# A change to a kernel

A Trainium2 kernel in Tile for eight cores. Each change is traced through the code before it is run; then its result is given, and at the end why.

## The inputs

From the reference program:

~~~python
kernel_name = 'mk_seq_preln_d1_jaxref_r8_8ba3ef'
~~~

The reference program's inputs, by name, type and shape, before any split over the cores:

~~~text
L0_attn_x: bfloat16 [4, 1024, 128]
L0_attn_Wq: bfloat16 [128, 128]
L0_attn_bq: bfloat16 [128]
L0_attn_Wk: bfloat16 [128, 128]
L0_attn_bk: bfloat16 [128]
L0_attn_Wv: bfloat16 [128, 128]
L0_attn_bv: bfloat16 [128]
L0_attn_Wo: bfloat16 [128, 128]
L0_attn_bo: bfloat16 [128]
L0_ffn_Wg: bfloat16 [128, 8]
L0_ffn_Ws1: bfloat16 [128, 256]
L0_ffn_Ws3: bfloat16 [128, 256]
L0_ffn_Ws2: bfloat16 [256, 128]
L0_ffn_We1: bfloat16 [8, 128, 256]
L0_ffn_We3: bfloat16 [8, 128, 256]
L0_ffn_We2: bfloat16 [8, 256, 128]
~~~

## The kernel

This version passes the check below.

~~~python
from contextlib import ExitStack
import ml_dtypes
import numpy as np
from concourse import bass, mybir
BF = mybir.dt.bfloat16
FH = mybir.dt.float16
F32 = mybir.dt.float32
ACT = mybir.ActivationFunctionType
ALU = mybir.AluOpType
ENG = mybir.EngineType
EPS = 1e-5
H, NS = 16, 4
SCALE = 1.0 / float(np.sqrt(8.0))
def input_shard_spec():
    return {"L0_attn_x": (("core_a", "core_b"), None, None)}
def kernel(tc, ins, outs):
    nc = tc.nc
    out = outs[0]
    x = ins["L0_attn_x"]
    par = nc.gpsimd.partition_id() & 1
    par_pe = {}
    k = np.arange(128)[:, None]
    i = np.arange(64)[None, :]
    masks = np.stack([np.where(k <= 2 * i + p, 1.0, 0.0) for p in range(2)], 0).astype(ml_dtypes.bfloat16)
    mask_d = nc.inline_tensor(masks, name="causal_masks")
    hm = np.zeros((128, H, 128), np.float16)
    for h in range(H):
        hm[8 * h : 8 * h + 8, h, :] = 1.0
    hm_d = nc.inline_tensor(hm, name="head_masks")
    eyes = np.stack([np.eye(128, dtype=ml_dtypes.bfloat16).view(np.float16), np.eye(128, dtype=np.float16)], 1)
    id_d = nc.inline_tensor(eyes, name="idents_bf_fh")
    with ExitStack() as st:
        cp = st.enter_context(tc.sbuf_pool(name="const", bufs=1))
        wk = st.enter_context(tc.sbuf_pool(name="work", bufs=2))
        pp = st.enter_context(tc.sbuf_pool(name="probs", bufs=10))
        sm = st.enter_context(tc.sbuf_pool(name="small", bufs=4))
        psS = st.enter_context(tc.psum_pool(name="psS", bufs=3))
        psA = st.enter_context(tc.psum_pool(name="psA", bufs=1))
        tl = st.enter_context(tc.sbuf_pool(name="tail", bufs=8))
        x4 = st.enter_context(tc.sbuf_pool(name="x2", bufs=NS))
        x_sb = cp.tile([128, 8, 128], BF, name="x_sb")
        xv = x[0].rearrange("(s p) d -> p s d", p=128)
        idents = cp.tile([128, 2, 128], FH, name="idents")
        ident, idh = idents[:, 0, :].bitcast(BF), idents[:, 1, :]
        wraw = cp.tile([128, 4, 128], BF, name="wraw")
        bqk = cp.tile([128, 2], BF, name="bqk")
        hmask = cp.tile([128, H, 128], FH, name="hmask")
        bvo = cp.tile([128, 2, 128], BF, name="bvo")
        cmask = cp.tile([128, 64], BF, name="cmask")
        xq = cp.tile([128, NS, 128], BF, name="xq")
        wg = cp.tile([128, 8], BF, name="wg")
        w1 = cp.tile([128, 9, 256], BF, name="w1")
        w3 = cp.tile([128, 9, 256], BF, name="w3")
        w2 = cp.tile([128, 9, 2, 128], BF, name="w2")
        def attn_in(nm):
            return ins["L0_attn_" + nm]
        def ffn_in(nm):
            return ins["L0_ffn_" + nm]
        nc.sync.dma_start(out=x_sb[:, 0:2, :], in_=xv[:, 0:2, :])
        nc.scalar.dma_start(out=idents[:], in_=id_d[:, :, :])
        nc.sync.dma_start(out=wraw[:, 0, :], in_=attn_in("Wq")[:, :])
        nc.scalar.dma_start(out=wraw[:, 1, :], in_=attn_in("Wk")[:, :])
        nc.sync.dma_start(out=x_sb[:, 2:4, :], in_=xv[:, 2:4, :])
        nc.sync.dma_start(out=bqk[:, 0:1], in_=attn_in("bq")[:, None])
        nc.sync.dma_start(out=hmask[:, 0:8, :], in_=hm_d[:, 0:8, :])
        nc.sync.dma_start(out=bqk[:, 1:2], in_=attn_in("bk")[:, None])
        nc.sync.dma_start(out=hmask[:, 8:16, :], in_=hm_d[:, 8:16, :])
        nc.sync.dma_start(out=wraw[:, 2, :], in_=attn_in("Wv")[:, :])
        nc.sync.dma_start(out=bvo[:, 0, :], in_=attn_in("bv")[None, :].to_broadcast([128, 128]))
        nc.sync.dma_start(out=x_sb[:, 4:8, :], in_=xv[:, 4:8, :])
        nc.sync.dma_start(out=wraw[:, 3, :], in_=attn_in("Wo")[:, :])
        nc.sync.dma_start(out=bvo[:, 1, :], in_=attn_in("bo")[None, :].to_broadcast([128, 128]))
        nc.sync.dma_start(out=wg[:], in_=ffn_in("Wg")[:, :])
        nc.sync.dma_start(out=w1[:, 8, :], in_=ffn_in("Ws1")[:, :])
        nc.sync.dma_start(out=w3[:, 8, :], in_=ffn_in("Ws3")[:, :])
        nc.sync.dma_start(out=w2[:, 8], in_=ffn_in("Ws2").rearrange("(c f) d -> f c d", f=128))
        nc.sync.dma_start(out=w1[:, 0:8, :], in_=ffn_in("We1").rearrange("e d f -> d e f"))
        nc.sync.dma_start(out=w3[:, 0:8, :], in_=ffn_in("We3").rearrange("e d f -> d e f"))
        for c in range(2):
            nc.sync.dma_start(out=w2[:, 0:8, c, :], in_=ffn_in("We2").rearrange("e (c f) d -> c f e d", f=128)[c])
        nhalf = cp.tile([128, 8], F32, name="nhalf")
        inv_e = cp.tile([128, 8], F32, name="inv_e")
        aall = cp.tile([128, NS, H, 8], FH, name="aall")
        vaug = cp.tile([128, 8, H, 9], BF, name="vaug")
        bqkf = cp.tile([128, 2], F32, name="bqkf")
        wT = cp.tile([128, 3, 128], BF, name="wT")
        woT = cp.tile([128, 128], FH, name="woT")
        epst = cp.tile([128, 1], F32, name="epst")
        xn = cp.tile([128, 8, 128], FH, name="xn")
        xT = cp.tile([128, 8, 128], FH, name="xT")
        kT = cp.tile([128, 8, 128], FH, name="kT")
        qm = [cp.tile([128, H, 128], FH, name=f"qm{j}") for j in range(NS)]
        mv = cp.tile([128, 8, 2], F32, name="mv")
        rstd = cp.tile([128, 8], F32, name="rstd")
        xb = cp.tile([128, NS, 128], F32, name="xb")
        osb = [cp.tile([128, 128], BF, name=f"osb{j}") for j in range(NS)]
        every = [cp.tile([128, 8, 128], BF, name=f"every{j}") for j in range(NS)]
        xTq = xT[:].rearrange("p s t -> p (s t)").rearrange("p (j i t) -> p j i t", j=NS, t=2)
        sched = ExitStack()
        sched.enter_context(tc.manual_schedule(engines={ENG.PE, ENG.Activation, ENG.DVE, ENG.Pool}))
        qs = {}
        def bn(src, mvt):
            stt = sm.tile([128, 6], F32, name="bnst")
            nc.vector.bn_stats(stt[:], src)
            nc.vector.bn_aggr(mvt, stt[:])
        sts = {}
        def p_stats1(j):
            sts[j] = sm.tile([128, 2, 6], F32, name="bnst2")
            for n in range(2):
                nc.vector.bn_stats(sts[j][:, n, :], x_sb[:, 2 * j + n, :])
        def p_stats2(j):
            for n in range(2):
                nc.vector.bn_aggr(mv[:, 2 * j + n, :], sts[j][:, n, :])
        def p_stats(j):
            p_stats1(j)
            p_stats2(j)
        def p_rstd_pool(j):
            sl = slice(2 * j, 2 * j + 2)
            ve = sm.tile([128, 2], F32, name="ve")
            nc.vector.tensor_scalar_add(ve[:], mv[:, sl, 1], EPS)
            nc.gpsimd.tensor_tensor(rstd[:, sl], ve[:], nhalf[:, 0:2], ALU.pow)
        def p_xn(j, eng):
            for s in (2 * j, 2 * j + 1):
                eng.tensor_scalar(xn[:, s, :], x_sb[:, s, :], mv[:, s, 0:1], rstd[:, s : s + 1], ALU.subtract, ALU.mult)
        def p_slot():
            return psA.tile([128, 512], F32, tag="misc", name="pro")
        def p_xT_mm(j, slot=None):
            pt = (p_slot() if slot is None else slot)[:, 0:128].bitcast(FH).rearrange("p (s t) -> p s t", s=2)
            for s in (2 * j, 2 * j + 1):
                nc.tensor.transpose(pt[:, s - 2 * j, :], xn[:, s, :], idh)
            return pt
        def p_xT_cp(j, pt):
            nc.vector.tensor_copy(xT[:, 2 * j : 2 * j + 2, :], pt)
        def p_qk_mm(j, slot=None):
            pk = (p_slot() if slot is None else slot)
            nc.tensor.matmul(pk[:, 0:128], wT[:, 0, :], xTq[:, j, :, bass.ds(par_pe[0], 1)], start=True, stop=True)
            nc.tensor.matmul(pk[:, 256:512], wT[:, 1, :], xT[:, 2 * j : 2 * j + 2, :], start=True, stop=True)
            return pk
        def p_qk_cp(j, pk):
            q = wk.tile([128, 128], FH, name="q")
            qs[j] = q
            nc.vector.tensor_scalar_add(q[:], pk[:, 0:128], bqkf[:, 0:1])
        def p_kT(j, pk, eng):
            kp = pk[:, 256:512].rearrange("p (s t) -> p s t", s=2)
            kt = kT[:, 2 * j : 2 * j + 2, :]
            if eng is nc.scalar:
                nc.scalar.activation(kt, kp, ACT.Identity, bias=bqkf[:, 1:2])
            else:
                eng.tensor_scalar_add(kt, kp, bqkf[:, 1:2])
        def p_qm(j, eng, h0, n):
            eng.tensor_tensor(qm[j][:, h0 : h0 + n, :], qs[j][:].unsqueeze(1).to_broadcast([128, n, 128]), hmask[:, h0 : h0 + n, :], ALU.mult)
        def p_v_mm(j, slot=None):
            pv_ = (p_slot() if slot is None else slot)[:, 256:512].rearrange("p (s t) -> p s t", s=2)
            for s in (2 * j, 2 * j + 1):
                nc.tensor.matmul(pv_[:, s - 2 * j, :], xT[:, s, :], wT[:, 2, :], start=True, stop=True)
            return pv_
        def p_v_cp(j, pv_):
            for s in (2 * j, 2 * j + 1):
                nc.vector.tensor_tensor(
                    vaug[:, s, :, 0:8],
                    pv_[:, s - 2 * j, :].rearrange("p (h d) -> p h d", h=H),
                    bvo[:, 0, :].rearrange("p (h d) -> p h d", h=H),
                    ALU.add,
                )
        def p_wT_mm(n, slot=None):
            pw = (p_slot() if slot is None else slot)[:, 128:192].bitcast(BF)
            nc.tensor.transpose(pw, wraw[:, n, :], ident)
            return pw
        def p_wT_cp(n, pw):
            nc.vector.tensor_copy(woT[:] if n == 3 else wT[:, n, :], pw)
        units = []
        for j in range(NS):
            order = [2 * j, 2 * j + 1] + list(range(2 * j))
            for kb in order:
                if kb == 2 * j + 1:
                    units.append((j, kb, list(range(16)), 64))
                else:
                    units.append((j, kb, list(range(8)), 0))
                    units.append((j, kb, list(range(8, 16)), 0))
        n_u = len(units)
        s_tiles, p_tiles, pv_t = {}, {}, {}
        last_of = {j: max(u for u in range(n_u) if units[u][0] == j) for j in range(NS)}
        pv_left = {j: sum(len(un[2]) for un in units if un[0] == j) for j in range(NS)}
        pv_first = {j: True for j in range(NS)}
        def e_qk(u):
            j, kb, heads, c0 = units[u]
            n = len(heads)
            s = psS.tile([128, 1024], F32, tag="S", name="S")
            s_tiles[u] = s
            for g in range(2):
                hs = heads[g * n // 2 : (g + 1) * n // 2]
                nc.tensor.matmul(
                    s[:, 512 * g : 512 * (g + 1)], kT[:, kb, :], qm[j][:, hs[0] : hs[-1] + 1, c0:128], start=True, stop=True
                )
        def e_exp(u):
            j, kb, heads, c0 = units[u]
            n, w = len(heads), 128 - c0
            p = pp.tile([128, n, w], BF, tag="P", name="P")
            p_tiles[u] = p
            nc.scalar.activation(p[:], s_tiles.pop(u)[:].rearrange("p (h q) -> p h q", h=n), ACT.Exp, scale=SCALE)
            if kb >= 2 * j:
                for g in range(0, n, 8):
                    ph = p[:, g : g + 8, 0:64]
                    nc.gpsimd.tensor_tensor(ph, ph, cmask[:].unsqueeze(1).to_broadcast([128, 8, 64]), ALU.mult)
        def e_pv(u):
            j, kb, heads, c0 = units[u]
            if j not in pv_t:
                pv_t[j] = psA.tile([128, H, 9], F32, tag="pv", name="pv")
            p = p_tiles.pop(u)
            for a, h in enumerate(heads):
                pv_left[j] -= 1
                nc.tensor.matmul(
                    pv_t[j][c0:128, h, :], p[:, a, :], vaug[:, kb, h, :], start=pv_first[j], stop=pv_left[j] == 0, skip_group_check=True
                )
                pv_first[j] = False
        x1s, x2Ts, ys = {}, {}, {}
        def normalise(j):
            pv = pv_t[j]
            rl = sm.tile([128, H], F32, name="rl")
            return [
                lambda: nc.vector.reciprocal(rl[:], pv[:, :, 8]),
                lambda: nc.vector.tensor_tensor(aall[:, j], pv[:, :, 0:8], rl[:].unsqueeze(2).to_broadcast([128, H, 8]), ALU.mult),
            ]
        gates, wlast, scaled_Ts = {}, [], []
        def e_gate(key):
            gates[key][0] -= 1
            if gates[key][0]:
                return
            _, pg, ex = gates.pop(key)
            nc.scalar.activation(ex[:], pg[:, :, 0:2], ACT.Exp, scale=-1.0)
        def g_slot_post(js, tag, last):
            n, j0 = len(js), js[0]
            def bank(shape, dt, name):
                return psA.tile(shape, dt, tag=tag, name=name)
            def small(shape, name):
                return sm.tile(shape, F32, name=name + str(n))
            yield []
            pt = bank([128, n, 128], FH, "pat")
            for i in range(n):
                nc.tensor.transpose(pt[:, i, :], aall[:, j0 + i].rearrange("p h d -> p (h d)"), idh)
            yield None
            aT = wk.tile([128, n, 128], FH, name=f"aT{n}")
            yield [lambda: nc.vector.tensor_copy(aT[:], pt[:])]
            po = bank([128, n, 128], F32, "po")
            for i in range(n):
                nc.tensor.matmul(po[:, i, :], aT[:, i, :], woT[:], start=True, stop=True)
            yield None
            x1 = tl.tile([128, n, 128], F32, name=f"x1_{n}")
            mv2 = small([128, n, 2], "mv2")
            stt = small([128, n, 6], "bnst")
            ve = small([128, n], "ve2")
            for i in range(n):
                x1s[j0 + i] = x1[:, i, :]
            yield (
                [lambda: nc.vector.tensor_tensor(x1[:], po[:], xb[:, j0 : j0 + n, :], ALU.add)]
                + [lambda i=i: nc.vector.bn_stats(stt[:, i, :], x1[:, i, :]) for i in range(n)]
                + [lambda i=i: nc.vector.bn_aggr(mv2[:, i, :], stt[:, i, :]) for i in range(n)]
                + [lambda: nc.vector.tensor_scalar_add(ve[:], mv2[:, :, 1], EPS)]
            )
            r2 = small([128, n], "r2")
            nc.gpsimd.tensor_tensor(r2[:], ve[:], nhalf[:, 0:n], ALU.pow)
            yield None
            if not last:
                yield []
                yield None
            xn2 = wk.tile([128, n, 128], FH, name=f"xn2_{n}")
            yield [
                lambda i=i: nc.vector.tensor_scalar(
                    xn2[:, i, :], x1[:, i, :], mv2[:, i, 0:1], r2[:, i : i + 1], ALU.subtract, ALU.mult
                )
                for i in range(n)
            ]
            pt2 = bank([128, n, 128], FH, "pt2")
            for i in range(n):
                nc.tensor.transpose(pt2[:, i, :], xn2[:, i, :], idh)
            yield None
            x2T = x4.tile([128, n, 9, 128], FH, name=f"x2T{n}")
            for i in range(n):
                x2Ts[j0 + i] = x2T[:, i]
            yield [lambda: nc.vector.tensor_copy(x2T[:, :, 8, :], pt2[:])]
            pg = bank([128, n, 8], F32, "pg")
            for i in range(n):
                nc.tensor.matmul(pg[:, i, :], x2T[:, i, 8, :], wg[:], start=True, stop=True)
            yield None
            ex = small([128, n, 2], "ex")
            m8 = small([128, n, 8], "m8")
            mt = small([128, n, 8], "mt")
            rest = small([128, n, 8], "rest")
            keep = small([128, n, 8], "keep")
            k0 = small([128, n, 8], "k0")
            k1 = small([128, n, 8], "k1")
            den = small([128, n], "den")
            rden = small([128, n], "rden")
            wgt = sm.tile([128, n, 8], F32 if last else FH, name=f"wgt{n}")
            lg = small([128, n, 8], "lg")
            def wide(t, c):
                return t[:, :, c : c + 1].to_broadcast([128, n, 8])
            first = [lambda: nc.vector.tensor_copy(lg[:], pg[:])]
            first += [lambda i=i: nc.vector.max(m8[:, i, :], lg[:, i, :]) for i in range(n)]
            if last:
                first.append(lambda: nc.gpsimd.tensor_tensor(ex[:, 0], inv_e[:, 0:2], m8[:, 0, 0:2], ALU.pow))
            else:
                gates[tag] = [2, m8, ex]
            first += [lambda: nc.vector.memset(mt[:, :, 2:8], 3.0e38), lambda: nc.vector.tensor_copy(mt[:, :, 0:2], m8[:, :, 0:2])]
            first += [lambda i=i: nc.vector.match_replace(rest[:, i, :], mt[:, i, :], lg[:, i, :], -3.0e38) for i in range(n)]
            first += [
                lambda: nc.vector.tensor_tensor(keep[:], lg[:], rest[:], ALU.is_gt),
                lambda: nc.vector.tensor_tensor(k0[:], lg[:], wide(m8, 0), ALU.is_equal),
                lambda: nc.vector.tensor_tensor(k0[:], k0[:], keep[:], ALU.mult),
                lambda: nc.vector.tensor_tensor(k1[:], keep[:], k0[:], ALU.subtract),
            ]
            yield first
            yield None
            if not last:
                yield []
                yield None
            ops = [
                lambda: nc.vector.tensor_scalar(ex[:], ex[:], 1.0e37, 1.0, ALU.min, ALU.add),
                lambda: nc.vector.tensor_tensor(den[:], ex[:, :, 0], ex[:, :, 1], ALU.add),
                *([lambda: nc.vector.tensor_scalar_mul(den[:], den[:], 3.0)] if last else []),
                lambda: nc.vector.tensor_tensor(k0[:], k0[:], wide(ex, 1), ALU.mult),
                lambda: nc.vector.tensor_tensor(k1[:], k1[:], wide(ex, 0), ALU.mult),
                lambda: nc.vector.reciprocal(rden[:], den[:]),
                lambda: nc.vector.tensor_tensor(k0[:], k0[:], k1[:], ALU.add),
                lambda: nc.vector.tensor_tensor(wgt[:], k0[:], rden[:].unsqueeze(2).to_broadcast([128, n, 8]), ALU.mult),
            ]
            if last:
                wlast.append(wgt)
                yield ops
                yield None
                return
            xs = [wk.tile([128, 8, 128], FH, name=f"xs{i}") for i in range(n)]
            def scaled(i, c, eng):
                es = slice(4 * c, 4 * c + 4)
                eng.tensor_tensor(
                    xs[i][:, es, :],
                    xn2[:, i, :].unsqueeze(1).to_broadcast([128, 4, 128]),
                    wgt[:, i, es].unsqueeze(2).to_broadcast([128, 4, 128]),
                    ALU.mult,
                )
            def half(i, c, pt3):
                nc.vector.tensor_copy(x2T[:, i, 4 * c : 4 * c + 4, :], pt3[:, 4 * c : 4 * c + 4, :])
            def scaled_T(i):
                pt3 = bank([128, 8, 128], FH, "pt3")
                for e in range(8):
                    nc.tensor.transpose(pt3[:, e, :], xs[i][:, e, :], idh)
                return [lambda c=c: half(i, c, pt3) for c in range(2)]
            yield ops
            yield None
            yield [lambda c=c: scaled(0, c, nc.vector) for c in range(2)] + [
                lambda i=i, c=c: scaled(i, c, nc.gpsimd) for i in range(1, n) for c in range(2)
            ]
            scaled_Ts.extend(lambda i=i: scaled_T(i) for i in range(n))
            yield None
        def mm_h(o, j, e):
            for f in range(2):
                nc.tensor.matmul(o[:, f, :], w1[:, e, 128 * f : 128 * f + 128], x2Ts[j][:, 8, :], start=True, stop=True)
        def mm_g(o, j, e):
            for f in range(2):
                nc.tensor.matmul(o[:, f, :], w3[:, e, 128 * f : 128 * f + 128], x2Ts[j][:, 8 if j == NS - 1 else e, :], start=True, stop=True)
        pairs = [(j, 8) for j in range(NS - 1)] + [(j, e) for j in range(NS - 2) for e in range(8)]
        pairs += [(NS - 1, 8)] + [(NS - 1, e) for e in range(8)] + [(NS - 2, e) for e in range(8)]
        jobs = [pairs[i : i + 2] for i in range(0, len(pairs), 2)]
        j_tiles, j_silu, j_prod = {}, {}, {}
        def f_hg(k):
            s = psS.tile([128, 2, 2, 2, 128], F32, tag="S", name="hgw")
            j_tiles[k] = s
            for n, (j, e) in enumerate(jobs[k]):
                mm_h(s[:, 0, n], j, e)
            for n, (j, e) in enumerate(jobs[k]):
                mm_g(s[:, 1, n], j, e)
        def f_silu(k):
            a = tl.tile([128, 2, 2, 128], BF, tag="tsilu", name="tsilu")
            j_silu[k] = a
            nc.scalar.activation(a[:], j_tiles[k][:, 0], ACT.Silu)
        def f_prod(k):
            b = tl.tile([128, 2, 2, 128], BF, tag="tprod", name="tprod")
            j_prod[k] = b
            if k in on_pool:
                gs = tl.tile([128, 2, 2, 128], BF, tag="tgate", name="tgate")
                nc.scalar.copy(gs[:], j_tiles.pop(k)[:, 1])
                nc.gpsimd.tensor_tensor(b[:], gs[:], j_silu.pop(k)[:], ALU.mult)
            else:
                nc.vector.tensor_tensor(b[:], j_tiles.pop(k)[:, 1], j_silu.pop(k)[:], ALU.mult)
        def y_at(j, e):
            if j < NS - 1 or e == 8:
                if "all" not in y_t:
                    y_t["all"] = psA.tile([128, NS, 128], F32, tag="misc", name="yall")
                return "all", y_t["all"][:, j, :]
            key = e // 4
            if key not in y_t:
                y_t[key] = psA.tile([128, 4, 128], F32, tag="pv", name="ylast")
            return key, y_t[key][:, e % 4, :]
        def f_y(k):
            b = j_prod.pop(k)
            for n, (j, e) in enumerate(jobs[k]):
                key, dst = y_at(j, e)
                y_left[key] -= 1
                for f in range(2):
                    nc.tensor.matmul(
                        dst,
                        b[:, n, f, :],
                        w2[:, e, f, :],
                        start=key not in y_open,
                        stop=f == 1 and not y_left[key],
                        skip_group_check=True,
                    )
                    y_open.add(key)
        acc = {}
        def f_out(k):
            for j, e in jobs[k]:
                if j < NS - 1 and e == 7:
                    nc.vector.scalar_tensor_tensor(osb[j][:], y_t["all"][:, j, :], 1.0 / 3.0, x1s[j], ALU.mult, ALU.add)
                    send(j)
                elif j == NS - 1:
                    src = y_at(j, e)[1]
                    prev = x1s[j] if e == 8 else acc[0][:]
                    sc = 1.0 / 3.0 if e == 8 else wlast[0][:, 0, e : e + 1]
                    if e == 7:
                        dst = osb[j]
                    else:
                        dst = tl.tile([128, 128], F32, tag="acc", name="acc")
                    acc[0] = dst
                    nc.vector.scalar_tensor_tensor(dst[:], src, sc, prev, ALU.mult, ALU.add)
                    if e == 7:
                        send(j)
        y_t, y_open = {}, set()
        y_left = {"all": sum(j < NS - 1 or e == 8 for j, e in pairs), 0: 4, 1: 4}
        on_pool = {4, 6, 8, 10, 12, 14}
        def stage(name, queue):
            r = pe_phase(name, queue)
            if state[name] == "dve" and queue:
                r = pe_phase(name, queue)
            return r
        def phase2():
            while posts:
                for op in stage("posts", posts):
                    op()
                for key in list(gates):
                    e_gate(key)
            for dl, v in sorted(pend_pv):
                e_pv(v)
                if v == n_u - 2:
                    for op in scaled_Ts.pop(0)():
                        op()
            f_hg(1)
            tail = [g_slot_post([NS - 1], "pv", True)]
            state["tail"] = "dve"
            n_j = len(jobs)
            for op in normalise(NS - 1):
                op()
            done_y = 0
            k = 0
            while done_y < n_j:
                for _ in range(2):
                    lag = 4 if done_y in on_pool and k < n_j else 3
                    if not scaled_Ts and done_y < n_j and done_y <= k - lag:
                        f_y(done_y)
                        f_out(done_y)
                        done_y += 1
                chain = []
                if 2 <= k < n_j:
                    f_hg(k)
                if k in (0, 2):
                    chain = scaled_Ts.pop(0)()
                chain3 = stage("tail", tail)
                if k < n_j:
                    f_silu(k)
                for op in chain3 + chain:
                    op()
                if k < n_j:
                    f_prod(k)
                k += 1
        ov = out.rearrange("b (j p t) d -> j p b t d", j=NS, t=2)
        def send(j):
            inc = cc.remote_dma_broadcast_einops(every[j][:], osb[j][:], remote_sem=cc.sems[j], repeat="R p f -> S p R f")
            cc.wait_inc(cc.sems[j], inc, acquire=[every[j][:]])
            nc.sync.dma_start(out=ov[j], in_=every[j][:].rearrange("p (b t) d -> p b t d", t=2))
        cc = st.enter_context(tc.collective(replica_groups=[list(range(8))], shared_outs=[e[:] for e in every], sems=NS))
        warm = cp.tile([128, 512], FH, name="warm")
        nc.vector.memset(warm[:], 0.0)
        nc.vector.memset(epst[:], EPS)
        nc.gpsimd.memset(nhalf[:], -0.5)
        nc.gpsimd.memset(inv_e[:], float(np.exp(-1.0)))
        nc.gpsimd.dma_start(out=cmask[:], in_=mask_d[bass.ds(par, 1), :, :].rearrange("o k i -> (o k) i"))
        nc.gpsimd.tensor_copy(bqkf[:], bqk[:])
        wps = psA.tile([128, 512], F32, tag="pv", name="wps")
        def warm_up(n, w=512):
            for _ in range(n):
                nc.tensor.matmul(wps[:, 0:w], warm[:, 0:128], warm[:, 0:w], start=True, stop=True)
        warm_up(4)
        par_pe[0] = nc.tensor.partition_id() & 1
        p_stats(0)
        sd = sm.tile([128, 2], F32, name="sd")
        nc.scalar.activation(sd[:], mv[:, 0:2, 1], ACT.Sqrt, bias=epst[:])
        nc.vector.reciprocal(rstd[:, 0:2], sd[:])
        pw = psS.tile([128, 2, 128], BF, tag="S", name="pwqk")
        for n in range(2):
            nc.tensor.transpose(pw[:, n, :], wraw[:, n, :], ident)
        warm_up(3, 128)
        nc.scalar.copy(wT[:, 0:2, :], pw[:])
        nc.scalar.preload_act_table(ACT.Exp)
        p_xn(0, nc.vector)
        pt = p_xT_mm(0)
        warm_up(4, 128)
        p_xT_cp(0, pt)
        p_stats1(1)
        p_stats2(1)
        p_rstd_pool(1)
        nc.gpsimd.memset(vaug[:, :, :, 8:9], 1.0)
        nc.gpsimd.dma_start(
            out=xq[:], in_=x[0].rearrange("(j p t) d -> p j t d", p=128, t=2)[:, :, bass.ds(par, 1), :].rearrange("p j t d -> p j (t d)")
        )
        pk = p_qk_mm(0)
        warm_up(7, 128)
        p_qk_cp(0, pk)
        p_kT(0, pk, nc.scalar)
        p_qm(0, nc.vector, 0, 4)
        p_qm(0, nc.vector, 4, 4)
        e_qk(0)
        p_xn(1, nc.vector)
        pt = p_xT_mm(1)
        p_qm(0, nc.vector, 8, 8)
        e_qk(1)
        p_xT_cp(1, pt)
        pk1 = p_qk_mm(1)
        p_stats(2)
        p_rstd_pool(2)
        p_qk_cp(1, pk1)
        p_qm(1, nc.vector, 0, 4)
        p_qm(1, nc.vector, 4, 4)
        def g_prologue():
            yield []
            yield None
            yield [lambda: p_qm(1, nc.vector, 8, 8)]
            pw = p_wT_mm(2)
            yield None
            yield [lambda: p_wT_cp(2, pw), lambda: p_xn(2, nc.vector)]
            pvp0 = p_v_mm(0)
            yield None
            yield [lambda: p_v_cp(0, pvp0)]
            slot = p_slot()
            pt2 = p_xT_mm(2, slot)
            pvp1 = p_v_mm(1, slot)
            yield None
            yield [lambda: p_xT_cp(2, pt2), lambda: p_v_cp(1, pvp1)]
            pk2 = p_qk_mm(2)
            yield None
            yield [lambda: p_qk_cp(2, pk2), lambda: p_kT(2, pk2, nc.vector), lambda: p_stats1(3)]
            pw = p_wT_mm(3)
            yield None
            yield [lambda: p_qm(2, nc.vector, 0, 4), lambda: p_qm(2, nc.vector, 4, 4), lambda: p_stats2(3), lambda: p_rstd_pool(3)]
            yield None
            yield [lambda: p_wT_cp(3, pw), lambda: p_qm(2, nc.vector, 8, 8)]
            pvp2 = p_v_mm(2)
            yield None
            yield [lambda: p_v_cp(2, pvp2), lambda: p_xn(3, nc.vector)]
            pt3 = p_xT_mm(3)
            yield None
            yield [lambda: p_xT_cp(3, pt3)]
            pk3 = p_qk_mm(3)
            yield None
            yield [lambda: p_qk_cp(3, pk3), lambda: p_kT(3, pk3, nc.vector)]
            pvp3 = p_v_mm(3)
            yield None
            yield [lambda: p_qm(3, nc.vector, 0, 4), lambda: p_qm(3, nc.vector, 4, 4)]
            yield None
            nc.gpsimd.tensor_tensor(xb[:], xq[:], bvo[:, 1, :].unsqueeze(1).to_broadcast([128, NS, 128]), ALU.add)
            yield [lambda: p_v_cp(3, pvp3), lambda: p_qm(3, nc.vector, 8, 8)]
            yield None
        def resume(queue):
            while queue:
                r = next(queue[0], "end")
                if r != "end":
                    return r
                queue.pop(0)
            return None
        def weave(streams):
            streams = [list(x) for x in streams if x]
            while streams:
                for x in streams:
                    x.pop(0)()
                streams = [x for x in streams if x]
        pros, posts = [g_prologue()], []
        pend_pv, fin = [], []
        state = {"pros": "dve", "posts": "dve"}
        def pe_phase(name, queue):
            if state[name] == "pe" and queue:
                resume(queue)
                state[name] = "dve"
                return []
            if queue:
                r = resume(queue)
                if queue:
                    state[name] = "pe"
                return r or []
            return []
        for u in range(n_u):
            e_exp(u)
            if u == 1:
                p_kT(1, pk1, nc.scalar)
            for key in list(gates):
                e_gate(key)
            if u + 2 < n_u:
                e_qk(u + 2)
            streams = [normalise(j) for j in fin]
            if NS - 2 in fin:
                posts.append(g_slot_post(list(range(NS - 1)), "misc", False))
            fin = []
            post_ops = pe_phase("posts", posts)
            if state["posts"] == "dve" and posts:
                post_ops = pe_phase("posts", posts)
            pro_ops = pe_phase("pros", pros)
            if state["pros"] == "dve" and pros:
                pro_ops = pe_phase("pros", pros)
            weave([[f for x in streams for f in x]])
            weave([pro_ops])
            weave([post_ops])
            fresh = any(w >= 0 and units[w][0] != units[u][0] for w in (u - 1, u - 2))
            pend_pv.append((u + (4 if fresh else 3 if u < 3 else 2), u))
            for dl, v in sorted(pend_pv):
                if dl <= u:
                    e_pv(v)
                    pend_pv.remove((dl, v))
                    if pv_left[units[v][0]] == 0 and units[v][0] < NS - 1:
                        fin.append(units[v][0])
            if u == n_u - 2:
                f_hg(0)
        nc.scalar.preload_act_table_set("silu_and_others")
        phase2()
        sched.close()
~~~

## The check

Each version is built for the chip and then run in the instruction-level simulator with its race detector on. The run must end, and the outputs must be finite and agree with the reference within bounds. A version can fail by a data race, a semaphore race, a deadlock, NaN or inf, wrong values, a read of memory that it has not written, or a refusal by the build. The simulator fills memory that was never written with NaN and refuses most reads of bytes that still belong to an earlier tile. Tile gives a tile its slot at its first write; tiles of one tag take their slots in the order in which the code first writes them, while other ready work may be reordered; a deadlock over slots is found when the kernel is built. The race detector takes semaphore waits and drains, with what follows from them, as order. Queue order serves between TensorE's matmuls and transposes, except in the row-tile case below; on another engine it does not order a compute instruction's write after an earlier compute instruction's read, whatever the distance. It also counts as data races, when nothing orders them, two engines on one PSUM bank and 32-partition quadrant, reads included; two matmuls from different row tiles of one tiling mode into one bank and quadrant; and two Pool instructions in which different Q7 cores both read or both write the same 16 partitions, the cores being counted from each operand's start partition. A wait on an engine's compute instruction covers its earlier compute instructions. Most reads of SBUF or PSUM bytes last written under another tensor's name are refused, padding included.

## Change 1, to the kernel above

~~~diff
--- before.py
+++ after.py
@@ -10,6 +10,7 @@
 ENG = mybir.EngineType
 EPS = 1e-5
 H, NS = 16, 4
+POST_U = 17
 SCALE = 1.0 / float(np.sqrt(8.0))
 def input_shard_spec():
     return {"L0_attn_x": (("core_a", "core_b"), None, None)}
@@ -221,7 +222,7 @@
                 lambda: nc.vector.reciprocal(rl[:], pv[:, :, 8]),
                 lambda: nc.vector.tensor_tensor(aall[:, j], pv[:, :, 0:8], rl[:].unsqueeze(2).to_broadcast([128, H, 8]), ALU.mult),
             ]
-        gates, wlast, scaled_Ts = {}, [], []
+        gates, wlast = {}, []
         def e_gate(key):
             gates[key][0] -= 1
             if gates[key][0]:
@@ -233,19 +234,19 @@
             def bank(shape, dt, name):
                 return psA.tile(shape, dt, tag=tag, name=name)
             def small(shape, name):
-                return sm.tile(shape, F32, name=name + str(n))
+                return sm.tile(shape, F32, name=name + str(j0))
             yield []
             pt = bank([128, n, 128], FH, "pat")
             for i in range(n):
                 nc.tensor.transpose(pt[:, i, :], aall[:, j0 + i].rearrange("p h d -> p (h d)"), idh)
             yield None
-            aT = wk.tile([128, n, 128], FH, name=f"aT{n}")
+            aT = wk.tile([128, n, 128], FH, name=f"aT{j0}")
             yield [lambda: nc.vector.tensor_copy(aT[:], pt[:])]
             po = bank([128, n, 128], F32, "po")
             for i in range(n):
                 nc.tensor.matmul(po[:, i, :], aT[:, i, :], woT[:], start=True, stop=True)
             yield None
-            x1 = tl.tile([128, n, 128], F32, name=f"x1_{n}")
+            x1 = tl.tile([128, n, 128], F32, name=f"x1_{j0}")
             mv2 = small([128, n, 2], "mv2")
             stt = small([128, n, 6], "bnst")
             ve = small([128, n], "ve2")
@@ -263,7 +264,7 @@
             if not last:
                 yield []
                 yield None
-            xn2 = wk.tile([128, n, 128], FH, name=f"xn2_{n}")
+            xn2 = wk.tile([128, n, 128], FH, name=f"xn2_{j0}")
             yield [
                 lambda i=i: nc.vector.tensor_scalar(
                     xn2[:, i, :], x1[:, i, :], mv2[:, i, 0:1], r2[:, i : i + 1], ALU.subtract, ALU.mult
@@ -274,7 +275,7 @@
             for i in range(n):
                 nc.tensor.transpose(pt2[:, i, :], xn2[:, i, :], idh)
             yield None
-            x2T = x4.tile([128, n, 9, 128], FH, name=f"x2T{n}")
+            x2T = x4.tile([128, n, 9, 128], FH, name=f"x2T{j0}")
             for i in range(n):
                 x2Ts[j0 + i] = x2T[:, i]
             yield [lambda: nc.vector.tensor_copy(x2T[:, :, 8, :], pt2[:])]
@@ -291,7 +292,7 @@
             k1 = small([128, n, 8], "k1")
             den = small([128, n], "den")
             rden = small([128, n], "rden")
-            wgt = sm.tile([128, n, 8], F32 if last else FH, name=f"wgt{n}")
+            wgt = sm.tile([128, n, 8], F32 if last else FH, name=f"wgt{j0}")
             lg = small([128, n, 8], "lg")
             def wide(t, c):
                 return t[:, :, c : c + 1].to_broadcast([128, n, 8])
@@ -329,7 +330,7 @@
                 yield ops
                 yield None
                 return
-            xs = [wk.tile([128, 8, 128], FH, name=f"xs{i}") for i in range(n)]
+            xs = [wk.tile([128, 8, 128], FH, name=f"xs{j0 + i}") for i in range(n)]
             def scaled(i, c, eng):
                 es = slice(4 * c, 4 * c + 4)
                 eng.tensor_tensor(
@@ -350,7 +351,12 @@
             yield [lambda c=c: scaled(0, c, nc.vector) for c in range(2)] + [
                 lambda i=i, c=c: scaled(i, c, nc.gpsimd) for i in range(1, n) for c in range(2)
             ]
-            scaled_Ts.extend(lambda i=i: scaled_T(i) for i in range(n))
+            yield None
+            yield []
+            for i in range(n):
+                ops = scaled_T(i)
+                yield None
+                yield ops
             yield None
         def mm_h(o, j, e):
             for f in range(2):
@@ -358,8 +364,8 @@
         def mm_g(o, j, e):
             for f in range(2):
                 nc.tensor.matmul(o[:, f, :], w3[:, e, 128 * f : 128 * f + 128], x2Ts[j][:, 8 if j == NS - 1 else e, :], start=True, stop=True)
-        pairs = [(j, 8) for j in range(NS - 1)] + [(j, e) for j in range(NS - 2) for e in range(8)]
-        pairs += [(NS - 1, 8)] + [(NS - 1, e) for e in range(8)] + [(NS - 2, e) for e in range(8)]
+        pairs = [(j, 8) for j in range(NS - 2)] + [(j, e) for j in range(NS - 2) for e in range(8)]
+        pairs += [(NS - 1, 8), (NS - 2, 8)] + [(NS - 1, e) for e in range(8)] + [(NS - 2, e) for e in range(8)]
         jobs = [pairs[i : i + 2] for i in range(0, len(pairs), 2)]
         j_tiles, j_silu, j_prod = {}, {}, {}
         def f_hg(k):
@@ -433,36 +439,27 @@
                 r = pe_phase(name, queue)
             return r
         def phase2():
-            while posts:
-                for op in stage("posts", posts):
-                    op()
-                for key in list(gates):
-                    e_gate(key)
             for dl, v in sorted(pend_pv):
                 e_pv(v)
-                if v == n_u - 2:
-                    for op in scaled_Ts.pop(0)():
-                        op()
             f_hg(1)
             tail = [g_slot_post([NS - 1], "pv", True)]
             state["tail"] = "dve"
             n_j = len(jobs)
             for op in normalise(NS - 1):
                 op()
-            done_y = 0
+            done_y = done_out = 0
             k = 0
-            while done_y < n_j:
+            while done_out < n_j:
                 for _ in range(2):
-                    lag = 4 if done_y in on_pool and k < n_j else 3
-                    if not scaled_Ts and done_y < n_j and done_y <= k - lag:
+                    ready = done_y < n_j and not (done_out < done_y and (NS - 1, 4) in jobs[done_y])
+                    if not posts and ready and (done_y <= k - 5 or k >= n_j):
                         f_y(done_y)
-                        f_out(done_y)
                         done_y += 1
-                chain = []
                 if 2 <= k < n_j:
                     f_hg(k)
-                if k in (0, 2):
-                    chain = scaled_Ts.pop(0)()
+                chain = stage("posts", posts)
+                for key in list(gates):
+                    e_gate(key)
                 chain3 = stage("tail", tail)
                 if k < n_j:
                     f_silu(k)
@@ -470,6 +467,9 @@
                     op()
                 if k < n_j:
                     f_prod(k)
+                while done_out < done_y - (1 if k < n_j and ready else 0):
+                    f_out(done_out)
+                    done_out += 1
                 k += 1
         ov = out.rearrange("b (j p t) d -> j p b t d", j=NS, t=2)
         def send(j):
@@ -604,8 +604,10 @@
             if u + 2 < n_u:
                 e_qk(u + 2)
             streams = [normalise(j) for j in fin]
+            if u == POST_U:
+                posts.append(g_slot_post(list(range(NS - 2)), "misc", False))
             if NS - 2 in fin:
-                posts.append(g_slot_post(list(range(NS - 1)), "misc", False))
+                posts.append(g_slot_post([NS - 2], "misc", False))
             fin = []
             post_ops = pe_phase("posts", posts)
             if state["posts"] == "dve" and posts:
~~~

### Trace

1. Hunks in order.
 - `POST_U = 17`: new constant.
 - `scaled_Ts` removed from the state line.
 - Names in `g_slot_post` take `j0` in place of `n` (tags in `sm`, `wk`, `tl`, `x4`); `xs` becomes `xs{j0 + i}`.
 - `scaled_T` moves into generator stages (tag "misc" in `psA`, bufs=1).
 - `pairs`: (2,8) moves next to (3,8).
 - `phase2`: posts are staged inside the k loop, lag 5, separate `done_out`.
 - Unit loop: one post generator for slots [0,1] at u == 17, a second for [2] once `NS - 2 in fin`.

2. Unit numbers: j=0 has 3 units (0-2), j=1 has 7 (3-9), j=2 has 11 (10-20), j=3 has 15 (21-35); n_u = 36. Unit 9 is due at u=11, so `normalise(1)` is emitted at u=12. Generator A ([0,1]) reads `aall[:, 0]` and `aall[:, 1]` at u=18, after both are written.

3. Does the prologue still hold "misc" when A starts? It yields `[]` at u=0 and then runs one PE part and one DVE part per u: v_mm(0) at 3, wT_mm(3) at 6, qk_mm(3) at 10, v_mm(3) at 11, `xb` and v_cp(3) at 12, end at 13. A begins at 17. `woT` (u=7) and `xb` (u=12) precede A's reads. Closed.

4. Generator A: u=17 `[]`; 18 pat and aT; 19 po and x1, statistics; 20 pow on `r2`, then `[]`; 21 xn2; 22 pt2 and x2T; 23 pg and `first`, gate = 2; 24 gate 1; 25 gate 0, so Exp is emitted at the head of u=25, after `m8` (u=23) and before `ops` (u=25); 26 scaled; 27 `[]`; 28 scaled_T(0) and its halves; 29 scaled_T(1) and its halves; 30 `yield None`, then the end. The second pt3 is first written at u=29, after the halves of the first were emitted at u=28. No "misc" tile is first written before the last access of its predecessor is emitted.

5. Generator B ([2]): unit 20 is due at u=22, fin = [2], so it is appended at u=23 together with `normalise(2)`. `resume` works on `queue[0]`, so B waits behind A. At u=30, `queue.pop(0)` falls through to B's `yield []`, and the state becomes "pe". u=31 pat, 32 po, 33 pow, 34 xn2, 35 pt2 and x2T. `gates["misc"]` was popped at u=25, so B's key is free.

6. B in `phase2`: k=0 pg and `first`, with `e_gate` in the same trip taking 2 to 1. k=1 the generator yields `[]` and the gate reaches 0: Exp is emitted after `m8`, which ran in k=0's op loop. k=2 `ops` reads `ex`. k=3 scaled, where only i=0 exists, on the Vector engine. k=4 `[]`. k=5 scaled_T(0) and its halves. k=6 end, posts empty. Exp now follows the preload of "silu_and_others". Could it use the wrong table? The Trainium skill's page "ScalarE: Activation LUTs" says a back-end pass puts a load before each activation that needs one, so this costs time only. How the preload call interacts with that pass is not printed.

7. Jobs: 2+16+2+8+8 = 36 pairs, 18 jobs. Job 0 = (0,8),(1,8); jobs 1-4 are j=0; 5-8 are j=1; 9 = (3,8),(2,8); 10-13 are (3,e); 14-17 are (2,e). f_hg(0) at u=34 reads x2T slot 8 of 0 and 1, written at u=22. f_hg(1) reads experts 0 and 1 of j=0, written at u=28. f_hg(9) at k=9 needs `x2Ts[3]`: the tail generator writes it at k=4 (k=0 `[]`, 1 pat, 2 po, 3 xn2, 4 pt2, 5 pg, 6 ops). f_hg(14) needs the experts of `x2Ts[2]`, written at k=5. All precede.

8. S slots (3): f_hg(0) takes unit 33's, f_hg(1) unit 34's, f_hg(2) unit 35's; each exp is already emitted. f_hg(3) takes job 0's, freed by f_prod(0) at k=0. Closed.

9. "misc" against `yall`: f_y requires `not posts`, so it first runs at k=7, after B's halves at k=5. k=7: jobs 0,1; k=8: 2,3; k=9: 4; then one per trip, job 11 at k=16. Do the products overflow 8 buffers? Before k=7, jobs 0-6 are live, 7 tiles; at k=7 two are consumed before f_prod(7). It fits. `tsilu` is released by each f_prod.

10. "pv" with one slot: `y_t[0]` opens at f_y(10), after the tail's last read of pg at k=5. `y_t[1]` opens at f_y(12), which needs f_out(11) emitted before it. At k=16, f_y(11) gives done_y=12 with done_out=10; the second trip finds (3,4) in jobs[12], so `ready` is False. The lag term is then 0 and f_out runs through job 11. At k=17 done_out == done_y == 12, so f_y(12) may run. No deadlock. At k=18 come f_y(13) and f_y(14), at k=19 15 and 16, at k=20 17; then `done_y < n_j` short-circuits the index and every f_out drains. The loop ends.

11. Sums: `y_left["all"]` = 27+1 = 28, and only the first matmul has start. All parts of j=0 are in jobs 0-4, of j=1 in 0 and 5-8, of j=2 in 9 and 14-17, so each e==7 read is complete. A delayed f_out may follow a later f_y to other columns of the bank; neither clears bits, and Tile orders accesses by bank within a tensor. The acc chain begins at (3,8) in job 9 and goes on e=0..7 in jobs 10-13. (2,8) in job 9 falls through both branches of f_out. `wlast` is filled at k=6, before f_out(10).

12. Do the names collide? "bnst" + "2" equals "bnst2" of `p_stats1`, in the same pool. Shapes are [128,1,6] and [128,2,6], both F32; a shared tag is sized to the larger. The four prologue tiles have their last read at u=6, B's tile comes at u=32, and bn_stats writes the 6 values that bn_aggr reads. Harmless. The "ve2" names become ve20, ve22, ve23; `k0`/`k1` give k00..k13, distinct.

13. Space: the n sums are 3+1 before and 2+1+1 after, so x2T stays 36864 B and x1 16384 B; only small padded tiles grow, by under 2 KiB. Total is near 190 KB against about 208 KiB. PSUM stays 6+1+1 banks.

14. Weighing: no fault was found. The riskiest access is the first write of `y_t[1]` in the single "pv" slot, closed by `ready = done_y < n_j and not (done_out < done_y and (NS - 1, 4) in jobs[done_y])`. The remaining doubts are the shared tag "bnst2" and Exp after the Silu preload. The version is expected to pass.

Verdict before the run: it passes the check (chance of passing: 90 in 100).

### Result

The version passed the check.

## Why change 1 passed

A near version deadlocked:

~~~text
concourse.bass_interp.DeadlockException: Deadlock detected!
Tile ylast_1376 (needed by I-1377, InstMatmult from kernel.py::406) is waiting for a slot of tag 'pv' of pool 'psA' (bufs=1); all of that tag's slots are held by ylast_1335.
If the tiles on a line above must be live at the same time, raise bufs= for their tag or give some of them another tag.
Core 0, ins I-1378, InstMatmult from kernel.py::406 deadlocked waiting for instruction I-1377, InstMatmult from kernel.py::406 to start in instruction I-1378
Core 0, ins I-1379, InstMatmult from kernel.py::406 deadlocked waiting for instruction I-1378, InstMatmult from kernel.py::406 to start in instruction I-1379
[cut]
~~~

From that version to this one:

~~~diff
--- before.py
+++ after.py
@@ -452,5 +452,6 @@
             while done_out < n_j:
                 for _ in range(2):
-                    if not posts and done_y < n_j and (done_y <= k - 5 or k >= n_j):
+                    ready = done_y < n_j and not (done_out < done_y and (NS - 1, 4) in jobs[done_y])
+                    if not posts and ready and (done_y <= k - 5 or k >= n_j):
                         f_y(done_y)
                         done_y += 1
@@ -467,5 +468,5 @@
                 if k < n_j:
                     f_prod(k)
-                while done_out < done_y - (1 if k < n_j else 0):
+                while done_out < done_y - (1 if k < n_j and ready else 0):
                     f_out(done_out)
                     done_out += 1
~~~

The easiest place to break is the single-slot tag "pv" in `psA`. `y_at` gives experts 0-3 of slot 3 one `ylast` tile and experts 4-7 a second one. The old kernel called `f_out` directly after each `f_y`, so the first tile was fully read before the second was written. The change lets `f_out` trail by a job.

With `ready`, trip k=16 issues `f_y(11)`, so done_y=12 and done_out=10. `jobs[12]` holds (3,4), so `ready` turns False, the held-back 1 becomes 0, and `f_out(10)` and `f_out(11)` are both emitted. `f_y(12)` follows at k=17, when the slot can be released.

The near version subtracts 1 whenever k < n_j. At k=16 it stops at done_out=11, and at k=17 it issues `f_y(12)` before `f_out(11)`, which still has to read the first tile. The message says that `ylast_1376` waits for a slot of tag 'pv' (bufs=1) held by `ylast_1335`. The differing lines are the `ready` test and its use in the `f_out` bound. The rule comes from the check's text: a tile takes its slot at its first write, and tiles of one tag are first written in code order.

The other shared slot, "misc", is kept by `not posts`: the last `scaled_T` copies are emitted at k=5, posts empties at k=6, and `yall` starts at k=7.

The trace in hindsight. The forecast was right. Step 10 decided it: it replayed k=16 and k=17 and found `f_out(11)` emitted before `f_y(12)`. Step 9 closed the "misc" handover. Recounted, the stage numbers, 36 units, 18 jobs, 28 entries in `y_left["all"]` and 36864 B hold. 

The pass settles for the check the two doubts left open in step 14: the shared name "bnst2" and Exp issued after the Silu preload. How the preload call meets the table-load pass is not printed, and a simulator pass says nothing about the chip there.

To carry over. When a consumer is made to trail its producer in a software-pipelined loop, replay the trips where a tag with bufs=1 changes tiles, and check that the old tile's last read is emitted before the new tile's first write.
